# Second-layer tail rework: finer gather signalling for the last group, the final scale-and-residual of twelve blocks moved to TensorE and ScalarE, and a split final store

A Trainium2 kernel in raw Bass, reviewed for correctness before it was run.

## The reference

~~~python
import numpy as np
import jax
import jax.numpy as jnp
def _softmax(x, axis=-1):
    return jax.nn.softmax(x, axis=axis)
def _gelu(x):
    return jax.nn.gelu(x, approximate=True)
def _silu(x):
    return jax.nn.silu(x)
def _sigmoid(x):
    return jax.nn.sigmoid(x)
def _layernorm(x, axis=-1, eps=1e-05):
    m = jnp.mean(x, axis=axis, keepdims=True)
    v = jnp.var(x, axis=axis, keepdims=True)
    return (x - m) / jnp.sqrt(v + eps)
def _scatter_add(tgt, idx, src, axis=0):
    return tgt.at[idx].add(src)
def _segment_sum(src, seg, n):
    return jax.ops.segment_sum(src, seg, n)
kernel_name = 'mk_gnn_preln_d2_gnn_r8_1e8d78'
def setup_inputs(seed: int=0):
    np.random.seed(seed)
    _w = jnp.asarray
    def _rec_inputs():
        import jax
        import jax.numpy as jnp
        _gk = jax.random.key(seed)
        x = -0.0001126 + 1 * jax.random.normal(jax.random.fold_in(_gk, 1), (3750, 256), jnp.float32)
        src = jax.random.randint(jax.random.fold_in(_gk, 2), (120000,), 0, 3750, jnp.int32)
        dst = jnp.minimum((3750 * jax.random.uniform(jax.random.fold_in(_gk, 3), (120000,)) ** 2.0).astype(jnp.int32), 29999)
        _o = jnp.argsort(dst, stable=True)
        src = src[_o]
        dst = dst[_o]
        edge_type_8 = jax.random.randint(jax.random.fold_in(_gk, 12), (120000,), 0, 8, jnp.int32)
        return (x, src, dst, edge_type_8)
    x, src, dst, edge_type_8 = _rec_inputs()
    def _L0_gnn_setup():
        import jax, jax.numpy as jnp
        import numpy as np
        N_NODES = 3750
        N_EDGES = 60000
        IN_FEAT = 256
        OUT_FEAT = 256
        N_RELS = 8
        N_HEADS = 4
        HEAD_DIM = OUT_FEAT // N_HEADS
        LEAKY_SLOPE = 0.2
        key = jax.random.key(seed)
        ks = jax.random.split(key, 8)
        inputs = jax.random.normal(ks[0], (N_NODES, IN_FEAT), dtype=jnp.float32)
        conv_weights = jax.random.normal(ks[1], (N_RELS, N_HEADS, IN_FEAT, HEAD_DIM), dtype=jnp.float32) * (1.0 / np.sqrt(IN_FEAT))
        attn_l = jax.random.normal(ks[2], (N_RELS, N_HEADS, HEAD_DIM), dtype=jnp.float32) * 0.1
        attn_r = jax.random.normal(ks[3], (N_RELS, N_HEADS, HEAD_DIM), dtype=jnp.float32) * 0.1
        h_bias = jax.random.normal(ks[4], (OUT_FEAT,), dtype=jnp.float32) * 0.02
        edge_src = jax.random.randint(ks[5], (N_EDGES,), 0, N_NODES, dtype=jnp.int32)
        edge_dst = jax.random.randint(ks[6], (N_EDGES,), 0, N_NODES, dtype=jnp.int32)
        edge_type = jax.random.randint(ks[7], (N_EDGES,), 0, N_RELS, dtype=jnp.int32)
        return {'inputs': inputs, 'conv_weights': conv_weights, 'attn_l': attn_l, 'attn_r': attn_r, 'h_bias': h_bias, 'edge_src': edge_src, 'edge_dst': edge_dst, 'edge_type': edge_type}
    _L0_gnn_all = _L0_gnn_setup()
    _L0_gnn_in = {k: v for k, v in _L0_gnn_all.items() if k in ('conv_weights', 'attn_l', 'attn_r', 'h_bias')}
    del _L0_gnn_all
    def _L1_gnn_setup():
        import jax, jax.numpy as jnp
        import numpy as np
        N_NODES = 2500
        N_EDGES = 80000
        D = 256
        N_RELS = 8
        N_BASES = 4
        LN_EPS = 1e-05
        key = jax.random.key(seed)
        ks = jax.random.split(key, 8)
        node_feats = jax.random.normal(ks[0], (N_NODES, D), dtype=jnp.float32)
        src = jax.random.randint(ks[1], (N_EDGES,), 0, N_NODES, dtype=jnp.int32)
        dst = jax.random.randint(ks[2], (N_EDGES,), 0, N_NODES, dtype=jnp.int32)
        edge_types = jax.random.randint(ks[3], (N_EDGES,), 0, N_RELS, dtype=jnp.int32)
        basis = jax.random.normal(ks[4], (N_BASES, D, D), dtype=jnp.float32) * (1.0 / np.sqrt(D))
        comp = jax.random.normal(ks[5], (N_RELS, N_BASES), dtype=jnp.float32) * (1.0 / np.sqrt(N_BASES))
        loop_w = jax.random.normal(ks[6], (D, D), dtype=jnp.float32) * (1.0 / np.sqrt(D))
        h_bias = jnp.zeros((D,), dtype=jnp.float32)
        ln_gamma = jnp.ones((D,), dtype=jnp.float32)
        ln_beta = jnp.zeros((D,), dtype=jnp.float32)
        return {'node_feats': node_feats, 'src': src, 'dst': dst, 'edge_types': edge_types, 'basis': basis, 'comp': comp, 'loop_w': loop_w, 'h_bias': h_bias, 'ln_gamma': ln_gamma, 'ln_beta': ln_beta}
    _L1_gnn_all = _L1_gnn_setup()
    _L1_gnn_in = {k: v for k, v in _L1_gnn_all.items() if k in ('basis', 'comp', 'loop_w', 'h_bias', 'ln_gamma', 'ln_beta')}
    del _L1_gnn_all
    return {'x': x, 'src': src, 'dst': dst, 'edge_type_8': edge_type_8, 'L0_gnn_conv_weights': _L0_gnn_in['conv_weights'], 'L0_gnn_attn_l': _L0_gnn_in['attn_l'], 'L0_gnn_attn_r': _L0_gnn_in['attn_r'], 'L0_gnn_h_bias': _L0_gnn_in['h_bias'], 'L1_gnn_basis': _L1_gnn_in['basis'], 'L1_gnn_comp': _L1_gnn_in['comp'], 'L1_gnn_loop_w': _L1_gnn_in['loop_w'], 'L1_gnn_h_bias': _L1_gnn_in['h_bias'], 'L1_gnn_ln_gamma': _L1_gnn_in['ln_gamma'], 'L1_gnn_ln_beta': _L1_gnn_in['ln_beta']}
def reference(x, src, dst, edge_type_8, L0_gnn_conv_weights, L0_gnn_attn_l, L0_gnn_attn_r, L0_gnn_h_bias, L1_gnn_basis, L1_gnn_comp, L1_gnn_loop_w, L1_gnn_h_bias, L1_gnn_ln_gamma, L1_gnn_ln_beta):
    import jax
    import jax.numpy as jnp
    def _L0_gnn_ref(inputs, conv_weights, attn_l, attn_r, h_bias, edge_src, edge_dst, edge_type):
        import jax, jax.numpy as jnp
        import numpy as np
        N_NODES = 3750
        N_EDGES = 60000
        IN_FEAT = 256
        OUT_FEAT = 256
        N_RELS = 8
        N_HEADS = 4
        HEAD_DIM = OUT_FEAT // N_HEADS
        LEAKY_SLOPE = 0.2
        feat_all = jnp.einsum('ni,rhid->rnhd', inputs, conv_weights)
        feat_src_e = feat_all[edge_type, edge_src]
        feat_dst_e = feat_all[edge_type, edge_dst]
        el = jnp.sum(feat_src_e * attn_l[edge_type], axis=-1)
        er = jnp.sum(feat_dst_e * attn_r[edge_type], axis=-1)
        e = jax.nn.leaky_relu(el + er, negative_slope=LEAKY_SLOPE)
        m = jax.ops.segment_max(e, edge_dst, num_segments=N_NODES)
        ex = jnp.exp(e - m[edge_dst])
        denom = jax.ops.segment_sum(ex, edge_dst, num_segments=N_NODES)
        alpha = ex / denom[edge_dst]
        h = jax.ops.segment_sum(alpha[..., None] * feat_src_e, edge_dst, num_segments=N_NODES)
        h = h.reshape(N_NODES, OUT_FEAT) + h_bias
        return h
    def _L1_gnn_ref(node_feats, src, dst, edge_types, basis, comp, loop_w, h_bias, ln_gamma, ln_beta):
        import jax, jax.numpy as jnp
        import numpy as np
        N_NODES = 2500
        N_EDGES = 80000
        D = 256
        N_RELS = 8
        N_BASES = 4
        LN_EPS = 1e-05
        W = jnp.einsum('rb,bio->rio', comp, basis)
        h_all = jnp.einsum('ni,rio->nro', node_feats, W)
        msgs = h_all[src, edge_types]
        agg = jax.ops.segment_sum(msgs, dst, num_segments=node_feats.shape[0])
        rgcn_out = agg + node_feats @ loop_w + h_bias
        h = jax.nn.gelu(rgcn_out + node_feats, approximate=False)
        mu = jnp.mean(h, axis=-1, keepdims=True)
        var = jnp.mean(jnp.square(h - mu), axis=-1, keepdims=True)
        return (h - mu) * jax.lax.rsqrt(var + LN_EPS) * ln_gamma + ln_beta
    h = jnp.maximum(_layernorm(x, axis=-1), 0.0)
    x = x + _L0_gnn_ref(h, L0_gnn_conv_weights, L0_gnn_attn_l, L0_gnn_attn_r, L0_gnn_h_bias, src, dst, edge_type_8)
    h = jnp.maximum(_layernorm(x, axis=-1), 0.0)
    x = x + _L1_gnn_ref(h, src, dst, edge_type_8, L1_gnn_basis, L1_gnn_comp, L1_gnn_loop_w, L1_gnn_h_bias, L1_gnn_ln_gamma, L1_gnn_ln_beta)
    return x
_drawn_inputs = setup_inputs
def setup_inputs(seed=0):
    import zlib
    import numpy as np
    out = dict(_drawn_inputs(seed))
    spreads = {'L1_gnn_h_bias': (0.0, 0.455), 'L1_gnn_ln_gamma': (1.0, 0.2), 'L1_gnn_ln_beta': (0.0, 0.1)}
    factors = {'L0_gnn_h_bias': 2.68}
    for name, (base, spread) in spreads.items():
        noise = np.random.default_rng([zlib.crc32(name.encode()), seed]).standard_normal(out[name].shape)
        drawn = base * np.exp(spread * noise) if base else spread * noise
        out[name] = jnp.asarray(drawn.astype(out[name].dtype))
    for name, factor in factors.items():
        out[name] = (out[name] * factor).astype(out[name].dtype)
    return out
~~~

## The kernel before

This version passed the check below.

Parts that the change does not touch are left out, as marked.

~~~python
from contextlib import ExitStack
import concourse.bass as bass
import numpy as np
from concourse import mybir
N, E, D, NREL, NH, HD = 3750, 120000, 256, 8, 4, 64
NB = 30
TAIL = N - (NB - 1) * 128
PAIRS = (E + NB * 255) // 256
CH = 2 * PAIRS
G = 32
KT = -(-CH // 128)
PAD = KT * 128 - CH
GROUPS = [(PAD, G - PAD)] + [(k, G) for k in range(G, KT * 128, G)]
SLOTS = E // 128 + NB
TWOS = (SLOTS - NB) // 2 * 2
GROUPS1 = [(k, min(G, SLOTS - k)) for k in range(0, SLOTS, G)]
UNITS = [(k, 2) for k in range(0, TWOS, 2)] + [(k, 1) for k in range(TWOS, SLOTS)]
ENT = 2 * NB + 1
ER, EC = 125, 960
PARTS = (slice(0, 112), slice(112, ER))
EP = E + 128
ROW0 = D + NH
FAR = 1048576.0
NEG = -1e30
CUT = 1e31
BIG = float(2.0**100)
F32, I32, BF16, FR = mybir.dt.float32, mybir.dt.int32, mybir.dt.bfloat16, mybir.dt.float32r
UPPER = -4096
ND = 5
CUTS = 15
TURN = 22
ALU = mybir.AluOpType
ACT = mybir.ActivationFunctionType
AX = mybir.AxisListType.X
VE, SE = mybir.EngineType.DVE, mybir.EngineType.Activation
def program(nc, x, src, dst, et, w0, al, ar, hb0, basis, comp, loopw, hb1, gam, bet, out):
    tab0 = nc.dram_tensor("tab0", [NB * 128 * NREL, ROW0], F32).ap()
    tab1 = nc.dram_tensor("tab1", [NB * 128 * NREL, D], F32).ap()
    w1d = [nc.dram_tensor(f"w1d{i}", [128, 2, 2304], F32).ap() for i in range(2)]
    sdst = nc.dram_tensor("sdst", [EP, 1], F32).ap()
    skey = nc.dram_tensor("skey", [EP, 1], F32).ap()
    okey = nc.dram_tensor("okey", [E], F32).ap()
    place = nc.dram_tensor("place", [N, 1], F32).ap()
    dlt = nc.dram_tensor("dlt", [KT * 128, 128], BF16).ap()
    typ = nc.dram_tensor("typ", [KT * 128, 128], BF16).ap()
    qd = nc.dram_tensor("qd", [KT * 128, 127], F32).ap()
    maskd = nc.dram_tensor("maskd", [6, KT, 4, 4, G], F32).ap()
    rtot = nc.dram_tensor("rtot", [ER], F32).ap()
    ctx = ExitStack()
    with ctx:
        def sb(name, shape, dt=F32):
            return ctx.enter_context(nc.sbuf_tensor(name, shape, dt))
        def sem(name):
            return ctx.enter_context(nc.semaphore(name))
        def over(name, shape, dt, at):
            return nc.alloc_sbuf_tensor_at(name, shape, dt, offset=at)[tuple(slice(None) for _ in shape)]
        X = sb("X", [128, NB, D])
        acc_at = nc.sbuf_base
        ACC = sb("ACC", [128, NB * ROW0])
        z_at = nc.sbuf_base
        Z = sb("Z", [128, 2 * G * ROW0])
        FE = Z[:, :].rearrange("p (s k f) -> p s k f", s=2, f=ROW0)
        ST = [Z[:, a:a + 2 * NREL * ROW0].rearrange("p (s r f) -> p s r f", s=2, f=ROW0) for a in (0, G * ROW0)]
        z0 = 2 * NREL * ROW0
        W0 = Z[:, z0:z0 + 4096].rearrange("p (c n) -> p c n", c=2)
        BAS = Z[:, z0 + 4096:z0 + 6144].rearrange("p (c b o) -> p c b o", c=2, b=4)
        PRD = Z[:, z0 + 6144:z0 + 8192]
        oh_at = nc.sbuf_base
        OHZ = sb("OHZ", [128, 2 * G * 128])
        OH = OHZ[:, :].rearrange("p (s k d) -> p s k d", s=2, d=128)
        ERB = ACC[:, 6656:6656 + NB * 32]
        DLB = OHZ[:, G * 128:].bitcast(BF16).rearrange("p (s k e) -> p s k e", s=2, e=128)
        ALR = (OHZ[:, 4800:6848], Z[:, z0 + 4096:z0 + 6144])
        DN, SN, TN, KN, JN = (OHZ[0:ER, EC * i:EC * (i + 1)] for i in range(5))
        TK = OHZ[:, 4800:5824].rearrange("p (t e) -> p t e", e=128)
        TL = OHZ[:, 5824:6848].rearrange("p (t e) -> p t e", e=128)
        H = OHZ[:, 6848:7360].rearrange("p (s f) -> p s f", s=2)
        H1 = OHZ[:, 6144:6912].rearrange("p (s f) -> p s f", s=3)
        MR = OHZ[0:48, 7360:7872].rearrange("p (g h k) -> p g h k", g=4, h=4)
# ... lines 80 to 82 left out
        DL = sb("DL", [128, KT * 128], BF16)
        KI = sb("KI", [128, KT * 128], I32)
        td_at = nc.sbuf_base
        TD = sb("TD", [128, KT, 128])
        TY = TD[:, :, :].rearrange("p t e -> p (t e)").bitcast(BF16).rearrange("p (s c) -> p s c", s=2)
        iob = sb("iob", [128, 128])
        IDX = sb("IDX", [128, 130])
# ... lines 90 to 96 left out
        WH = (over("wh0", [128, 2, 2048], FR, acc_at), over("wh1", [128, 2, 2048], FR, z_at + 4 * 4160))
        WX = (over("wx0", [128, 2, 2048], FR, z_at + 4 * z0 + 32768), over("wx1", [128, 2, 2048], FR, z_at))
        WL = (over("wlh", [128, 2, 256], FR, td_at), over("wlx", [128, 2, 256], FR, td_at + 2048))
        HX = (over("hx0", [128, 2, 2, 256], FR, acc_at + 16384), over("hx1", [128, 2, 2, 256], FR, z_at + 4 * 12480))
        HXA = over("hxa", [128, 2, ND, 256], FR, dl_at)
        ELB = sb("ELB", [128, ND, 32])
        HM = [t[:, a:a + 512].rearrange("p (s f) -> p s f", s=2) for t, a in ((ACC, 5120), (OHZ, 5632))]
        MT = ACC[:, 5632:7680]
# ... lines 105 to 134 left out
        ERM = sb("ERM", [128, 1024])
        HXL = over("hxl", [128, 2, 256], FR, erm_at + 2048)
        TLB = ERM[:, 0:512].bitcast(BF16).rearrange("p (t e) -> p t e", e=128)
        TYB = ERM[:, 512:1024].bitcast(BF16).rearrange("p (t e) -> p t e", e=128)
        LW = [ERM[:, 512 * i:512 * i + 512].rearrange("p (c o) -> p c o", c=2) for i in range(2)]
        ERG = sb("ERG", [128, G // 2, 96], BF16)
        TI = OHZ[:, 1920:2944].bitcast(I32).rearrange("p (t e) -> p t e", e=128)
# ... lines 142 to 148 left out
        TDF = TD[:, :, :].rearrange("p t e -> p (t e)")
# ... lines 150 to 153 left out
        EV = sb("EV", [128, G * 4])
        E2 = sb("E2", [128, G * 4])
        QQ = sb("QQ", [128, 129])
        FW = sb("FW", [128, 128])
        BW = sb("BW", [128, 128])
        MX = sb("MX", [128, 128])
        ZR = sb("ZR", [128, 128])
        EX = sb("EX", [128, 128])
        PK = sb("PK", [128, 2])
        RV = sb("RV", [1, 2, 128])
        MK = sb("MK", [1, 6, 128])
        MA = sb("MA", [128, 6, KT])
        MB = sb("MB", [128, 4, KT])
        MC = sb("MC", [128, 2, KT])
        sf = sb("sf", [1, 128])
        tb = sb("tb", [1, 128])
        CF = sb("CF", [1, 2, 128])
        CC = sb("CC", [128, 2])
# ... lines 172 to 183 left out
        PB = [ctx.enter_context(nc.psum_tensor(f"PB{i}", [128, 512], F32)) for i in range(8)]
# ... lines 185 to 187 left out
        def sort_if_needed(e):
# ... lines 189 to 207 left out
            def piece(i, second):
# ... lines 209 to 231 left out
                if second:
# ... lines 233 to 235 left out
                    e.indirect_dma_start(sdst, at, dcf, None).then_inc(q_p[second], 16)
                    e.indirect_dma_start(skey, at, key, None).then_inc(q_p[second], 16)
                    hold(q_p[second], (i + 1) * 32)
                hold(q_s[second], (i + 1) * 16)
# ... lines 240 to 308 left out
        NG = len(GROUPS)
        full = (NB - 1) * 128
        XS = ((0, 2), (2, 6), (6, 14), (14, 22), (22, NB - 1))
        NORMS = [(0, 2), (2, 6)] + [(a, a + 3) for a in range(6, NB, 3)]
        NPAIR = CH // 2
        NUNIT = len(UNITS)
        FIN = 11
# ... lines 316 to 333 left out
        def units_before(k):
            return sum(a < k for a, n in UNITS)
        def units_of(g):
            k0, n = GROUPS1[g]
            return range(units_before(k0), units_before(k0 + n))
# ... lines 339 to 349 left out
            return 1 if GROUPS[g][1] == G else 4
        def added_in_turn(g):
            return 0 if GROUPS[g][1] <= 8 else 9 if g == NG - 1 else 4
        def cuts(g):
            return (6, 10, 14) if g == NG - 1 else (5, 8, 11)
        def landed(layer, g, k):
            if layer == 0:
                return d_fe[g % 2][0], sum(16 * GROUPS[i][1] for i in range(g % 2, g + 1, 2))
            before = sum(16 * GROUPS[i][1] for i in range(g % 2, NG, 2)) if k == 0 else 0
            return d_fe[g % 2][k], before + sum(16 * max(0, min(8, GROUPS1[i][1] - 8 * k)) for i in range(g % 2, g + 1, 2))
        def alone(b):
            return b % 5 in (0, 2)
        def so_far(b, kind):
            return sum(alone(k) == kind for k in range(b + 1))
        class Order:
            def __init__(self, own):
                self.own, self.count, self.past = own, {}, []
            def of(self, s=None):
                s = s or self.own
                self.count[s.num] = n = self.count.get(s.num, 0) + 1
                self.past = [(s, n), *self.past[:1]]
                return s, 1
            def last(self, k=1):
                return self.past[k - 1]
        def head_rows(n):
            return (lambda t: t.rearrange("p (h k) -> p h k", h=4),
                    lambda t: t.rearrange("p (h k) -> p h k", h=4)[:, :, 0],
                    lambda t: t.rearrange("p (h k) -> p h k", h=4)[:, :, n - 1])
        cgv, g0, m0, fz, fe, fm = (g4[:, i, :] for i in range(6))
        rings = (6, 7, 1, 0), (6, 7, 1, 2, 3)
        def bank(p):
            return PB[rings[0][p % 4] if p < NPAIR else rings[1][(p - NPAIR) % 5]]
        def by_chunk(t):
            return t.rearrange("(t p) -> p t", p=128)
        ctx.enter_context(nc.allow_non_contiguous_dma(reason="columns of at most 125 words"))
        block = ctx.enter_context(nc.Block())
        @block.sync
        def _(sp):
# ... lines 388 to 397 left out
            def load_behind(b):
# ... lines 399 to 411 left out
                if b == 9:
                    sp.dma_start(X[0:TAIL, NB - 1, :], x[full:N, :]).then_inc(d_x[5], 16)
                    sp.wait_ge(s_lw, 1)
                    for i in range(2):
# ... lines 416 to 421 left out
            for layer in range(2):
                to = (tab0, tab1)[layer].rearrange("(b p r) f -> b p r f", p=128, r=NREL)
                for b in range(NB):
# ... lines 425 to 433 left out
                    if layer == 0 and b == ND:
                        sp.wait_ge(s_tl, ND)
                        for k in range(ND):
                            sp.dma_start(to[k][:, :, D:ROW0], ELB[:, k, :].rearrange("p (r h) -> p r h", h=4)).then_inc(d_el, 16)
                    sp.wait_ge(s_ev, 3 * i + 3)
                    sp.wait_ge(s_e0, i + 1)
# ... lines 440 to 442 left out
                    width = D if layer == 1 or late else ROW0
                    sp.dma_start(to[b][:, :, 0:width], ST[layer][:, b % 2, :, 0:width]).then_inc(d_tab[b % 2], 16)
                    if layer == 0:
                        load_behind(b)
# ... lines 447 to 514 left out
                sp.wait_ge(d_lws, 32)
                sp.wait_ge(s_pair, pair_no(NG - 2, G // 4))
                sp.dma_start(WX[1].bitcast(F32), w1d[1][:, :, 0:2048]).then_inc(d_wj[1], 16)
                sp.wait_ge(s_pair, pair_no(NG - 1, 0))
                sp.dma_start(WH[1].bitcast(F32), w1d[0][:, :, 0:2048]).then_inc(d_wj[0], 16)
            for b in range(4, NB - 1, 5):
                sp.wait_ge(s_ap, so_far(b, True))
                sp.wait_ge(s_pl, so_far(b, False))
                sp.dma_start(out[(b - 4) * 128:(b + 1) * 128, :].rearrange("(b p) f -> p b f", p=128),
                             X[:, b - 4:b + 1, :]).then_inc(d_out, 16)
            sp.wait_ge(s_ap, so_far(NB - 1, True))
            sp.wait_ge(s_pl, so_far(NB - 1, False))
            sp.dma_start(out[25 * 128:full, :].rearrange("(b p) f -> p b f", p=128), X[:, 25:NB - 1, :]).then_inc(d_out, 16)
            sp.dma_start(out[full:N, :], X[0:TAIL, NB - 1, :]).then_inc(d_out, 16)
            sp.wait_ge(d_out, 7 * 16)
        @block.gpsimd
        def _(pool):
            o = Order(o_pool)
            pool.memset(IDX[:, :], 0.0).then_inc(*o.of())
            pool.memset(MX[:, :], 0.0).then_inc(*o.of())
            pool.memset(ZR[:, :], 0.0).then_inc(*o.of())
            pool.memset(ones[:, :], 1.0).then_inc(*o.of())
            pool.memset(zer[:, :], 0.0).then_inc(*o.of())
            pool.memset(QQ[:, :], 0.0).then_inc(*o.of())
            pool.memset(sp4[:, :], 0.0).then_inc(*o.of())
            pool.memset(cnp[:, :], 0.0).then_inc(*o.of())
            pool.iota(iob[:, :], [[1, 128]], base=0, channel_multiplier=0,
                      allow_small_or_imprecise_dtypes=True).then_inc(*o.of())
            pool.iota(io30[:, :], [[1, NB]], base=0, channel_multiplier=0,
                      allow_small_or_imprecise_dtypes=True).then_inc(*o.of())
            pool.iota(key16[:, :], [[32, 4], [1, 4]], base=0, channel_multiplier=0,
                      allow_small_or_imprecise_dtypes=True).then_inc(*o.of())
            pool.iota(kid[:, :], [[128, KT]], base=0, channel_multiplier=1,
                      allow_small_or_imprecise_dtypes=True).then_inc(*o.of())
            pool.wait_ge(*o.last())
            pool.affine_select(out=ident[:, :], in_=ident[:, :], compare_op=ALU.not_equal, fill=1.0,
# ... lines 551 to 596 left out
            for t in range(KT):
                at = bass.IndirectOffsetOnAxis(ap=offi[:, t:t + 1], axis=0)
                pool.indirect_dma_start(TD[:, t, :], None, sdst, at).then_inc(d_off, 16)
                pool.indirect_dma_start(TK[:, t, :], None, skey, at).then_inc(d_off, 16)
            relation_weights(1, range(5, NREL))
            def fetch(layer, g, tab, width):
                k0, n = (GROUPS, GROUPS1)[layer][g]
                for k in range(n):
                    if k % 8 == 0 and g >= 2:
                        pool.wait_ge(s_pair, NPAIR + units_before(k0 - 2 * G + k + 8) if layer else
                                     min(pair_no(g - 2, k // 2 + 4), pair_no(g - 1, 0)))
                    at = bass.IndirectOffsetOnAxis(ap=KI[:, k0 + k:k0 + k + 1], axis=0)
                    pool.indirect_dma_start(FE[:, g % 2, k, 0:width], None, tab, at).then_inc(d_fe[g % 2][k // 8 * layer], 16)
            pool.wait_ge(s_mm, 5 * NB)
            pool.wait_ge(s_ev, 3 * NB)
            pool.wait_ge(s_kt, KT)
            pool.wait_ge(d_el, 16 * ND)
            for i in range(2):
                pool.wait_ge(d_tab[i], 16 * NB // 2)
                pool.wait_ge(d_w1[i], 32)
            for g in range(NG):
                fetch(0, g, tab0, ROW0)
            pool.wait_ge(s_es, NG)
            for t in range(KT):
                at = bass.IndirectOffsetOnAxis(ap=offi1[:, t:t + 1], axis=0)
                pool.indirect_dma_start(TD[:, t, :], None, sdst, at).then_inc(d_off, 16)
                pool.indirect_dma_start(ERM[:, 128 * t:128 * t + 128], None, skey, at).then_inc(d_off, 16)
            pool.wait_ge(d_off, 16 * 4 * KT)
            pool.tensor_tensor(TD[:, :, :], TD[:, :, :], lo1[:, :].unsqueeze(2).to_broadcast([128, KT, 128]),
                               ALU.subtract).then_inc(*o.of(s_loc))
            pool.wait_ge(s_kt, KT + 4)
            pool.tensor_copy(KI[:, :], TDF).then_inc(*o.of(s_loc))
# ... lines 629 to 635 left out
            for b in range(NB):
                if not alone(b):
                    pool.wait_ge(s_first, so_far(b, False))
                    pool.tensor_tensor(X[:, b, :], X[:, b, :], ACC[:, ROW0 * b:ROW0 * b + D], ALU.add).then_inc(*o.of(s_pl))
        @block.vector
        def _(dv):
# ... lines 642 to 644 left out
            dv.wait_ge(s_const, 1)
            dv.tensor_copy(idb[:, :], ident[:, :]).then_inc(*o.of())
            dv.tensor_copy(pid[:, 0:1], kid[:, 0:1]).then_inc(*o.of())
            dv.wait_ge(*o.last())
# ... lines 649 to 655 left out
            def norm_scale(a, b, no):
                dv.wait_ge(*o.last())
                dv.tensor_scalar(ve[:, a:b], mv[:, a:b, 1], 1e-5, None, ALU.add).then_inc(*o.of(s_ve))
                dv.wait_ge(s_sd, no)
                dv.reciprocal(rs[:, a:b], sd[:, a:b]).then_inc(*o.of())
                dv.wait_ge(*o.last())
                dv.scalar_tensor_tensor(nmr[:, a:b], mv[:, a:b, 0], -1.0, rs[:, a:b], ALU.mult,
                                        ALU.mult).then_inc(*o.of(s_nm))
            def first_stats(k):
# ... lines 665 to 667 left out
                dv.wait_ge(*o.last())
                dv.bn_aggr(mv[:, k, :], st6[:, k, :]).then_inc(*o.of())
            def first_norm(i):
                a, b = NORMS[i]
# ... lines 672 to 674 left out
            def split(raw, rest, tmp):
                dv.wait_ge(*o.last())
                dv.tensor_scalar(tmp.bitcast(I32), raw.bitcast(I32), UPPER, None, ALU.bitwise_and).then_inc(*o.of(s_wm))
                dv.wait_ge(*o.last())
                dv.tensor_tensor(rest, raw, tmp, ALU.subtract).then_inc(*o.of(s_wx))
            def flat(t):
                return t.rearrange("p c n -> p (c n)")
            def remainder(layer, b):
# ... lines 683 to 692 left out
                dv.wait_ge(*o.last())
                dv.tensor_tensor(hx_of(layer, b, 1), t, HM[layer][:, s, :], ALU.subtract).then_inc(*o.of(s_lo))
            def fold(i):
                a, c, u = i // 4, i // 2 % 2, i % 2
# ... lines 697 to 708 left out
            def split_weights(c, half):
# ... lines 710 to 713 left out
                dv.wait_ge(*o.last())
                dv.tensor_tensor(raw, raw, up, ALU.subtract).then_inc(*o.of(s_ws if half else None))
            def split_loop():
                raw, up = (t.rearrange("p c o -> p (c o)") for t in LW)
# ... lines 718 to 720 left out
                dv.wait_ge(*o.last())
                dv.tensor_tensor(raw, raw, up, ALU.subtract).then_inc(*o.of(s_lw))
            def units_first():
                def on(ins):
# ... lines 725 to 1053 left out
            def attend(g):
# ... lines 1055 to 1086 left out
                L, B = RV[:, 0, 0:R], RV[:, 1, 0:R]
# ... lines 1088 to 1128 left out
                if g:
                    dv.wait_ge(s_ff, g)
                    dv.tensor_scalar(F4[:, :], PB[4][:, 400:404], 1.0, None, ALU.add).then_inc(*o.of())
                dv.wait_ge(s_wt, g + 1)
                dv.tensor_copy(FE[:, s, 0:n, D:ROW0],
                               PB[5][:, 256:256 + R].rearrange("p (h k) -> p k h", h=4)).then_inc(*o.of(s_ef))
# ... lines 1135 to 1191 left out
            def finish(b):
                s = b % 2
                a = ACC[:, ROW0 * b:ROW0 * b + D].rearrange("p (h d) -> p h d", h=4)
                dv.wait_ge(*o.last())
                dv.tensor_scalar(dn4[:, s, :], ACC[:, ROW0 * b + D:ROW0 * (b + 1)], 1e-30, None, ALU.max).then_inc(*o.of())
                dv.wait_ge(*o.last())
                dv.reciprocal(rc4[:, s, :], dn4[:, s, :]).then_inc(*o.of())
# ... lines 1199 to 1207 left out
                dv.wait_ge(*o.last())
                dv.bn_aggr(mv[:, b, :], st6[:, b, :]).then_inc(*o.of())
                norm_scale(b, b + 1, FIN + b)
            for i in range(5):
# ... lines 1212 to 1234 left out
            dv.tensor_copy(shift, rows[:, 3, :]).then_inc(*o.of())
            dv.tensor_copy(gamma, rows[:, 2, :]).then_inc(*o.of())
            dv.wait_ge(*o.last())
            onehot(0)
            onehot(1)
            def own_rest(b):
# ... lines 1241 to 1243 left out
                dv.tensor_scalar(m.bitcast(I32), t.bitcast(I32), UPPER, None, ALU.bitwise_and).then_inc(*o.of(s_hm))
                dv.wait_ge(*o.last())
                dv.tensor_tensor(HXL[:, 1, :], t, m, ALU.subtract).then_inc(*o.of(s_lo))
            def own_product(b):
                a = ACC[:, ROW0 * b:ROW0 * b + D]
                dv.wait_ge(s_mm, 9 * NB + b + 1)
                dv.wait_ge(*o.last())
                dv.tensor_tensor(a, a, PB[4][:, D:2 * D], ALU.add).then_inc(*o.of(s_tl))
            for g in range(len(GROUPS1)):
                for n in (2, 1):
                    units = [u for u in units_of(g) if UNITS[u][1] == n]
                    for i in range(0, len(units), 16):
                        load_units(units[i:i + 16])
                        for u in units[i:i + 16]:
                            add(u, D, NPAIR)
                            if u - units_of(g)[0] == 3 and g:
                                own_product(g - 1)
                            if u - units_of(g)[0] == 7 and g < NB:
                                own_rest(g)
                if g < NB:
                    dv.wait_ge(s_h, 2 * NB + g + 1)
                    dv.tensor_tensor(X[:, g, :], X[:, g, :], shift, ALU.add).then_inc(*o.of())
                if g + 2 < len(GROUPS1):
                    onehot(g + 2)
            def stats(first):
                for b in range(first, first + 10):
                    dv.wait_ge(s_ge, b + 1)
                    dv.wait_ge(*o.last(2))
                    dv.bn_stats(st6[:, b, :], ACC[:, ROW0 * b:ROW0 * b + D]).then_inc(*o.of())
                    dv.wait_ge(*o.last())
                    dv.bn_aggr(mv[:, b, :], st6[:, b, :]).then_inc(*o.of())
            stats(0)
            stats(10)
            dv.wait_ge(s_ge, NB)
            dv.wait_ge(*o.last())
            dv.tensor_scalar(mv[:, 20:NB, 0], sm[:, 0, 20:NB], 1.0 / D, None, ALU.mult).then_inc(*o.of())
            dv.tensor_scalar(sm[:, 1, 20:NB], sm[:, 0, 20:NB], -1.0 / D, None, ALU.mult).then_inc(*o.of(s_nmean))
            norm_scale(0, 10, FIN + NB)
            for first in range(0, NB, 10):
                if first == 0:
                    norm_scale(10, 20, FIN + NB + 1)
                for b in range(first, first + 10):
                    a, r = ACC[:, ROW0 * b:ROW0 * b + D], X[:, b, :]
                    if alone(b):
                        dv.wait_ge(*o.last(2))
                        dv.scalar_tensor_tensor(a, a, mv[:, b, 0:1], gamma, ALU.subtract, ALU.mult).then_inc(*o.of())
                        dv.wait_ge(*o.last())
                        dv.scalar_tensor_tensor(r, a, rs[:, b:b + 1], r, ALU.mult, ALU.add).then_inc(*o.of(s_ap))
                    else:
                        dv.wait_ge(s_id, so_far(b, False))
                        dv.tensor_tensor(a, a, gamma, ALU.mult).then_inc(*o.of(s_first))
                if first == 10:
                    dv.wait_ge(s_sq, 10)
                    dv.wait_ge(*o.last())
                    dv.tensor_scalar(mv[:, 20:NB, 1], mv[:, 20:NB, 1], 1.0 / D, None, ALU.mult).then_inc(*o.of())
                    norm_scale(20, NB, FIN + NB + 2)
        @block.scalar
        def _(ac):
            o = Order(o_act)
            def root(a, b, no):
                ac.wait_ge(s_ve, no)
                ac.activation(sd[:, a:b], ve[:, a:b], ACT.Sqrt).then_inc(*o.of(s_sd))
            def relu(layer, b):
# ... lines 1307 to 1312 left out
                ac.activation(h_of(layer, b), X[:, b, :], ACT.Relu, bias=nmr[:, b:b + 1],
                              scale=rs[:, b:b + 1]).then_inc(*o.of(s_h))
            def upper(layer, b):
                s, i = b % 2, NB * layer + b
                ac.wait_ge(s_hm, i + 1)
                if reuses_hx(layer, b):
                    ac.wait_ge(s_mm, last_product(layer, b - 2))
                ac.activation(hx_of(layer, b, 0), HM[layer][:, s, :], ACT.Copy).then_inc(*o.of(s_hi))
            def columns(layer, b, j):
                s, i = b % 2, NB * layer + b
# ... lines 1323 to 1325 left out
                ac.activation(ST[layer][:, s, 2 * j:2 * j + 2, 0:D], PB[j][:, :].rearrange("p (r f) -> p r f", r=2),
                              ACT.Copy).then_inc(*o.of(s_ev))
            root(0, 2, 1)
            for layer in range(2):
# ... lines 1330 to 1335 left out
                for i in range(2 if layer == 1 else 0):
                    ac.wait_ge(s_pt, KT + i + 3)
                    ac.activation(TDF[:, 512 * i:512 * i + 512], PB[4 + i][:, :], ACT.Copy).then_inc(*o.of(s_kt))
                for j in range(4 if layer == 0 else 0):
                    n = slice(512 * j, 512 * j + 512)
                    for c in range(2):
                        i = 2 * j + c
                        ac.wait_ge(s_wm, i + 1)
                        ac.activation(WH[0][:, c, n], MT[:, 512 * (i % 4):512 * (i % 4) + 512], ACT.Copy).then_inc(*o.of(s_wh))
                    if j in (0, 2):
                        upper(layer, j // 2)
                for b in range(NB):
# ... lines 1348 to 1354 left out
                    if layer == 0 and b == ND - 1:
                        ac.wait_ge(s_wm, 9)
                        ac.activation(weh[:, :, :].rearrange("p c n -> p (c n)"), MT[:, 0:128], ACT.Copy).then_inc(*o.of(s_wh))
                    if layer == 1 and b + 2 < NB:
                        root(b + 2, b + 3, FIN + b + 2)
# ... lines 1360 to 1365 left out
                def turned(g):
# ... lines 1367 to 1369 left out
                    ac.wait_ge(*o.last())
                    ac.activation(d, d, ACT.Relu, bias=ones[:, 0:1], scale=-1.0).then_inc(*o.of(s_tu))
                def stage(g):
                    k0, n = GROUPS[g]
# ... lines 1374 to 1379 left out
                    for q in range(n // 2):
                        ac.activation(ERG[:, q, :].rearrange("p (i r) -> p i r", i=3), ER3[:, :, bass.ds(at[q], 32)],
                                      ACT.Copy).then_inc(*o.of(s_eg if q == n // 2 - 1 else None))
                turned(0)
                ac.wait_ge(s_er, 1)
                ac.wait_ge(s_blk, 1)
                stage(0)
                for g in range(NG):
                    k0, n = GROUPS[g]
                    R = 4 * n
# ... lines 1390 to 1393 left out
                    ac.activation(fe, fz, ACT.Exp).then_inc(*o.of(s_fx))
                    ac.wait_ge(s_zr, g + 1)
                    ac.activation(EX[0:R, :], ZR[0:R, :], ACT.Exp).then_inc(*o.of(s_xr))
                ac.activation(sm[:, 0, 0:1], ones[:, 0:1], ACT.Sqrt).then_inc(*o.of())
                ac.wait_ge(s_oh, batch_no(NG - 1, G))
                for i in range(2):
                    ac.wait_ge(s_pt, KT + i + 1)
                    ac.activation(DL[:, 512 * i:512 * i + 512], PB[2 + i][:, :], ACT.Copy).then_inc(*o.of(s_kt))
            ac.wait_ge(s_pt, KT + 4)
            for b in range(NB):
                if b:
                    ac.wait_ge(s_tr, 2 * NB + b)
                ac.activation(ERM[:, 0:256], X[:, b, :], ACT.Relu, bias=nmr[:, b:b + 1], scale=rs[:, b:b + 1]).then_inc(*o.of(s_h))
                ac.wait_ge(s_hm, 2 * NB + b + 1)
                if b:
                    ac.wait_ge(s_mm, 9 * NB + b)
                ac.activation(HXL[:, 0, :], ERM[:, 256:512], ACT.Copy).then_inc(*o.of(s_hi))
            ac.wait_ge(s_tl, 3 * NB)
            ac.wait_ge(s_add, NPAIR + NUNIT)
            for b in range(NB):
                a = ACC[:, ROW0 * b:ROW0 * b + D]
                if b < 20:
                    ac.activation(a, a, ACT.Gelu).then_inc(*o.of(s_ge))
                else:
                    ac.activation(a, a, ACT.Gelu, accum_out=sm[:, 0, b:b + 1]).then_inc(*o.of(s_ge))
            def scaled(first):
                ac.wait_ge(s_nm, FIN + NB + first // 10)
                for b in range(first, first + 10):
                    a = ACC[:, ROW0 * b:ROW0 * b + D]
                    if not alone(b):
                        ac.activation(a, a, ACT.Identity, bias=nmr[:, b:b + 1], scale=rs[:, b:b + 1]).then_inc(*o.of(s_id))
            root(0, 10, FIN + NB)
            root(10, 20, FIN + NB + 1)
            scaled(0)
            ac.wait_ge(s_nmean, 1)
            for b in range(20, NB):
                if b >= 22:
                    ac.wait_ge(s_sq, b - 21)
                ac.activation(H0[:, b % 2, :], ACC[:, ROW0 * b:ROW0 * b + D], ACT.Square, bias=sm[:, 1, b:b + 1],
                              accum_out=mv[:, b, 1:2]).then_inc(*o.of(s_sq))
            scaled(10)
            root(20, NB, FIN + NB + 2)
            scaled(20)
        @block.tensor
        def _(pe):
            def flip(layer, b):
                s, i = b % 2, NB * layer + b
                pe.wait_ge(s_h, i + 1)
                if b > 1:
                    pe.wait_ge(s_lo, i - 1)
                pe.transpose(PB[6 + s][:, 0:128], h_of(layer, b)[:, 0:128], ident[:, :])
                pe.transpose(PB[6 + s][:, 128:256], h_of(layer, b)[:, 128:256], ident[:, :]).then_inc(s_tr, 1)
            def product(upper, lower, to, parts):
                for i, hx in enumerate((upper, lower)):
                    for c in range(2):
# ... lines 1449 to 1477 left out
            pair = 0
            def weigh(g, k, n, width, slot):
                nonlocal pair
                if 4 <= pair < NPAIR:
# ... lines 1482 to 1491 left out
            for b in range(NB):
# ... lines 1493 to 1503 left out
                if b == CUTS:
                    pe.wait_ge(s_cn, 1)
                    pe.matmul(PB[5][:, 256:288], ones[0:ER, :], cnp[0:ER, 0:32], start=True, stop=True).then_inc(s_cs, 1)
                if b in (CUTS + 2, CUTS + 5):
                    i = (b - CUTS) // 5
                    pe.wait_ge(s_bkc, i + 1)
                    pe.transpose(PB[5][0:KT, 256 + 128 * i:384 + 128 * i], bkc[:, :], ident[:, :]).then_inc(s_bt, 1)
                if 0 <= b - TURN < KT:
                    t = b - TURN
# ... lines 1513 to 1518 left out
                    pe.transpose(PB[5][:, 256:384], TL[:, t, :], ident[:, :])
                    pe.transpose(PB[5][:, 384:512], TK[:, t, :], ident[:, :]).then_inc(s_pt, 1)
            def scores(g, half):
                k0, n = GROUPS[g]
# ... lines 1523 to 1561 left out
            pe.matmul(PB[5][:, 257:256 + KT], MX[:, :], dl[:, 0:KT - 1], start=False, stop=False)
            pe.matmul(PB[5][:, 256:256 + KT], ident[0:1, :], no, start=False, stop=True).then_inc(s_dp, 1)
            pe.wait_ge(s_m, 3)
            pe.matmul(PB[5][:, 264:264 + KT], after, co, start=True, stop=False)
            pe.matmul(PB[5][:, 264:263 + KT], ZR[:, :], co[:, 1:KT], start=False, stop=False)
            pe.matmul(PB[5][:, 264:264 + KT], ident[0:1, :], none, start=False, stop=True).then_inc(s_nx, 1)
            pe.wait_ge(s_m, 4)
            pe.transpose(PB[5][0:48, 384:512], MA[:, :, :].rearrange("p i t -> p (i t)"), ident[:, :]).then_inc(s_mt, 1)
            for half in range(halves(0)):
                scores(0, half)
            select(0)
            pe.wait_ge(s_acc, 1)
            for g in range(NG):
                k0, n = GROUPS[g]
                R = 4 * n
                pe.wait_ge(s_e2, g + 1)
                pe.transpose(PB[4][0:R, 0:128], E2[:, 0:R], ident[:, :]).then_inc(s_et, 1)
                late(g - 1, 4, cuts(g)[0])
                pe.wait_ge(s_pk, g + 1)
                pe.transpose(PB[5][0:1, 0:R], PK[0:R, 0:1], ident[0:R, 0:R])
                pe.transpose(PB[5][0:1, 128:128 + R], PK[0:R, 1:2], ident[0:R, 0:R]).then_inc(s_row, 1)
                late(g - 1, *cuts(g)[0:2])
                pe.wait_ge(s_cf, g + 1)
                pe.matmul(PB[4][0:R, 256:257], CF[:, 0, 0:R], ones[0:1, 0:1], start=True, stop=True)
                pe.matmul(PB[4][0:R, 257:258], CF[:, 1, 0:R], ones[0:1, 0:1], start=True, stop=True).then_inc(s_cc, 1)
                late(g - 1, *cuts(g)[1:3])
                pe.wait_ge(s_xr, g + 1)
                pe.transpose(PB[5][:, 256:256 + R], EX[0:R, :], ident[0:R, 0:R]).then_inc(s_wt, 1)
                if g:
                    pe.wait_ge(s_fm1, g)
                    pe.matmul(PB[4][:, 400:404], OH[0:1, 0, 0, :], fm, start=True, stop=True).then_inc(s_ff, 1)
                late(g - 1, cuts(g)[2], 16)
                if g + 1 < NG:
# ... lines 1595 to 1617 left out
            def own_flip(b):
                pe.wait_ge(s_h, 2 * NB + b + 1)
                pe.wait_ge(s_tl, 2 * NB + b)
                pe.transpose(PB[4][:, 0:128], ERM[:, 0:128], ident[:, :])
                pe.transpose(PB[4][:, 128:256], ERM[:, 128:256], ident[:, :]).then_inc(s_tr, 1)
            def own_product(b):
                if b == 0:
                    pe.wait_ge(d_wj[2], 16)
                    pe.wait_ge(d_wj[3], 16)
                pe.wait_ge(s_hi, 2 * NB + b + 1)
                pe.wait_ge(s_lo, 2 * NB + b + 1)
                product(HXL[:, 0, :], HXL[:, 1, :], PB[4][:, D:2 * D], [lambda c, w=w: w[:, c, :] for w in WL])
            for g in range(len(GROUPS1)):
                pe.wait_ge(s_o1, g + 1)
                for u in units_of(g):
                    k, n = UNITS[u]
                    if k % 8 == 0:
                        pe.wait_ge(*landed(1, g, k % G // 8))
                    weigh(g, k % G, n, D, g % 2)
                    if u - units_of(g)[0] == 3 and g < NB:
                        own_flip(g)
                    if u - units_of(g)[0] == 11 and g < NB:
                        own_product(g)
_INS = ['x', 'src', 'dst', 'edge_type_8', 'L0_gnn_conv_weights', 'L0_gnn_attn_l', 'L0_gnn_attn_r', 'L0_gnn_h_bias',
        'L1_gnn_basis', 'L1_gnn_comp', 'L1_gnn_loop_w', 'L1_gnn_h_bias', 'L1_gnn_ln_gamma', 'L1_gnn_ln_beta']
def kernel(**inputs):
    import concourse.bacc as _bacc
    from concourse.bass_utils import run_bass_kernel_spmd as _run
    nc = _bacc.Bacc("TRN2", target_bir_lowering=False, num_devices=1)
    arrays, args = {}, []
    for name in _INS:
        a = np.asarray(inputs[name])
        if name == 'L0_gnn_conv_weights':
# ... lines 1651 to 1653 left out
        args.append(nc.dram_tensor(f"in_{name}", a.shape, mybir.dt.from_np(a.dtype), kind="ExternalInput").ap())
    o = nc.dram_tensor("out_0", (N, D), F32, kind="ExternalOutput").ap()
# ... lines 1656 to 1659 left out
~~~

## The change

The change shortens the end of the kernel. The last, short gather group of layer 1 is signalled in pieces of four chunks, so that TensorE can start before all seven have landed. For the blocks that the Vector engine finished alone, the scale by `rs` and the residual add become two accumulating matmuls, with `ident` and a diagonal of `rs`, which ScalarE copies from PSUM into `X`. A Gelu table preload, an earlier last `own_product` and a split output store take further latency off the end.

~~~diff
--- before.py
+++ after.py
@@ -355,9 +355,11 @@
         def landed(layer, g, k):
             if layer == 0:
                 return d_fe[g % 2][0], sum(16 * GROUPS[i][1] for i in range(g % 2, g + 1, 2))
             before = sum(16 * GROUPS[i][1] for i in range(g % 2, NG, 2)) if k == 0 else 0
-            return d_fe[g % 2][k], before + sum(16 * max(0, min(8, GROUPS1[i][1] - 8 * k)) for i in range(g % 2, g + 1, 2))
+            return d_fe[g % 2][k], before + sum(16 * (part(i, c) == k) for i in range(g % 2, g + 1, 2) for c in range(GROUPS1[i][1]))
+        def part(g, c):
+            return c // 4 if g == len(GROUPS1) - 1 else c // 8
         def alone(b):
             return b % 5 in (0, 2)
         def so_far(b, kind):
             return sum(alone(k) == kind for k in range(b + 1))
@@ -374,8 +376,9 @@
         def head_rows(n):
             return (lambda t: t.rearrange("p (h k) -> p h k", h=4),
                     lambda t: t.rearrange("p (h k) -> p h k", h=4)[:, :, 0],
                     lambda t: t.rearrange("p (h k) -> p h k", h=4)[:, :, n - 1])
+        diag = FW, BW, MX, ZR
         cgv, g0, m0, fz, fe, fm = (g4[:, i, :] for i in range(6))
         rings = (6, 7, 1, 0), (6, 7, 1, 2, 3)
         def bank(p):
             return PB[rings[0][p % 4] if p < NPAIR else rings[1][(p - NPAIR) % 5]]
@@ -522,12 +525,14 @@
                 sp.wait_ge(s_pl, so_far(b, False))
                 sp.dma_start(out[(b - 4) * 128:(b + 1) * 128, :].rearrange("(b p) f -> p b f", p=128),
                              X[:, b - 4:b + 1, :]).then_inc(d_out, 16)
             sp.wait_ge(s_ap, so_far(NB - 1, True))
+            sp.wait_ge(s_pl, so_far(NB - 3, False))
+            sp.dma_start(out[25 * 128:28 * 128, :].rearrange("(b p) f -> p b f", p=128), X[:, 25:28, :]).then_inc(d_out, 16)
             sp.wait_ge(s_pl, so_far(NB - 1, False))
-            sp.dma_start(out[25 * 128:full, :].rearrange("(b p) f -> p b f", p=128), X[:, 25:NB - 1, :]).then_inc(d_out, 16)
+            sp.dma_start(out[28 * 128:full, :], X[:, NB - 2, :]).then_inc(d_out, 16)
             sp.dma_start(out[full:N, :], X[0:TAIL, NB - 1, :]).then_inc(d_out, 16)
-            sp.wait_ge(d_out, 7 * 16)
+            sp.wait_ge(d_out, 8 * 16)
         @block.gpsimd
         def _(pool):
             o = Order(o_pool)
             pool.memset(IDX[:, :], 0.0).then_inc(*o.of())
@@ -605,9 +610,9 @@
                     if k % 8 == 0 and g >= 2:
                         pool.wait_ge(s_pair, NPAIR + units_before(k0 - 2 * G + k + 8) if layer else
                                      min(pair_no(g - 2, k // 2 + 4), pair_no(g - 1, 0)))
                     at = bass.IndirectOffsetOnAxis(ap=KI[:, k0 + k:k0 + k + 1], axis=0)
-                    pool.indirect_dma_start(FE[:, g % 2, k, 0:width], None, tab, at).then_inc(d_fe[g % 2][k // 8 * layer], 16)
+                    pool.indirect_dma_start(FE[:, g % 2, k, 0:width], None, tab, at).then_inc(d_fe[g % 2][part(g, k) * layer], 16)
             pool.wait_ge(s_mm, 5 * NB)
             pool.wait_ge(s_ev, 3 * NB)
             pool.wait_ge(s_kt, KT)
             pool.wait_ge(d_el, 16 * ND)
@@ -1249,15 +1254,17 @@
                 dv.wait_ge(s_mm, 9 * NB + b + 1)
                 dv.wait_ge(*o.last())
                 dv.tensor_tensor(a, a, PB[4][:, D:2 * D], ALU.add).then_inc(*o.of(s_tl))
             for g in range(len(GROUPS1)):
+                if g == NB:
+                    own_product(g - 1)
                 for n in (2, 1):
                     units = [u for u in units_of(g) if UNITS[u][1] == n]
                     for i in range(0, len(units), 16):
                         load_units(units[i:i + 16])
                         for u in units[i:i + 16]:
                             add(u, D, NPAIR)
-                            if u - units_of(g)[0] == 3 and g:
+                            if u - units_of(g)[0] == 3 and 0 < g < NB:
                                 own_product(g - 1)
                             if u - units_of(g)[0] == 7 and g < NB:
                                 own_rest(g)
                 if g < NB:
@@ -1281,18 +1288,21 @@
             norm_scale(0, 10, FIN + NB)
             for first in range(0, NB, 10):
                 if first == 0:
                     norm_scale(10, 20, FIN + NB + 1)
-                for b in range(first, first + 10):
-                    a, r = ACC[:, ROW0 * b:ROW0 * b + D], X[:, b, :]
-                    if alone(b):
-                        dv.wait_ge(*o.last(2))
-                        dv.scalar_tensor_tensor(a, a, mv[:, b, 0:1], gamma, ALU.subtract, ALU.mult).then_inc(*o.of())
-                        dv.wait_ge(*o.last())
-                        dv.scalar_tensor_tensor(r, a, rs[:, b:b + 1], r, ALU.mult, ALU.add).then_inc(*o.of(s_ap))
-                    else:
-                        dv.wait_ge(s_id, so_far(b, False))
-                        dv.tensor_tensor(a, a, gamma, ALU.mult).then_inc(*o.of(s_first))
+                blocks = range(first, first + 10)
+                for b in (b for b in blocks if alone(b)):
+                    i, a = so_far(b, True) - 1, ACC[:, ROW0 * b:ROW0 * b + D]
+                    dv.wait_ge(*o.last(2))
+                    dv.scalar_tensor_tensor(a, a, mv[:, b, 0:1], gamma, ALU.subtract, ALU.mult).then_inc(*o.of())
+                    if i > 3:
+                        dv.wait_ge(s_wt, NG + i - 3)
+                    dv.wait_ge(*o.last(2))
+                    dv.tensor_scalar(diag[i % 4][:, :], ident[:, :], rs[:, b:b + 1], None, ALU.mult).then_inc(*o.of(s_zr))
+                for b in (b for b in blocks if not alone(b)):
+                    a = ACC[:, ROW0 * b:ROW0 * b + D]
+                    dv.wait_ge(s_id, so_far(b, False))
+                    dv.tensor_tensor(a, a, gamma, ALU.mult).then_inc(*o.of(s_first))
                 if first == 10:
                     dv.wait_ge(s_sq, 10)
                     dv.wait_ge(*o.last())
                     dv.tensor_scalar(mv[:, 20:NB, 1], mv[:, 20:NB, 1], 1.0 / D, None, ALU.mult).then_inc(*o.of())
@@ -1407,8 +1417,9 @@
                 ac.wait_ge(s_hm, 2 * NB + b + 1)
                 if b:
                     ac.wait_ge(s_mm, 9 * NB + b)
                 ac.activation(HXL[:, 0, :], ERM[:, 256:512], ACT.Copy).then_inc(*o.of(s_hi))
+            ac.activation(sm[:, 0, 0:1], ones[:, 0:1], ACT.Gelu).then_inc(*o.of())
             ac.wait_ge(s_tl, 3 * NB)
             ac.wait_ge(s_add, NPAIR + NUNIT)
             for b in range(NB):
                 a = ACC[:, ROW0 * b:ROW0 * b + D]
@@ -1421,8 +1432,14 @@
                 for b in range(first, first + 10):
                     a = ACC[:, ROW0 * b:ROW0 * b + D]
                     if not alone(b):
                         ac.activation(a, a, ACT.Identity, bias=nmr[:, b:b + 1], scale=rs[:, b:b + 1]).then_inc(*o.of(s_id))
+            def taken(first):
+                for b in range(first, first + 10):
+                    if alone(b):
+                        i = so_far(b, True) - 1
+                        ac.wait_ge(s_wt, NG + i + 1)
+                        ac.activation(X[:, b, :], PB[1 + i % 4][:, 0:D], ACT.Copy).then_inc(*o.of(s_ap))
             root(0, 10, FIN + NB)
             root(10, 20, FIN + NB + 1)
             scaled(0)
             ac.wait_ge(s_nmean, 1)
@@ -1430,11 +1447,14 @@
                 if b >= 22:
                     ac.wait_ge(s_sq, b - 21)
                 ac.activation(H0[:, b % 2, :], ACC[:, ROW0 * b:ROW0 * b + D], ACT.Square, bias=sm[:, 1, b:b + 1],
                               accum_out=mv[:, b, 1:2]).then_inc(*o.of(s_sq))
+            taken(0)
             scaled(10)
+            taken(10)
             root(20, NB, FIN + NB + 2)
             scaled(20)
+            taken(20)
         @block.tensor
         def _(pe):
             def flip(layer, b):
                 s, i = b % 2, NB * layer + b
@@ -1630,15 +1650,23 @@
             for g in range(len(GROUPS1)):
                 pe.wait_ge(s_o1, g + 1)
                 for u in units_of(g):
                     k, n = UNITS[u]
-                    if k % 8 == 0:
-                        pe.wait_ge(*landed(1, g, k % G // 8))
+                    if k % G == 0 or part(g, k % G) != part(g, k % G - 1):
+                        pe.wait_ge(*landed(1, g, part(g, k % G)))
                     weigh(g, k % G, n, D, g % 2)
                     if u - units_of(g)[0] == 3 and g < NB:
                         own_flip(g)
                     if u - units_of(g)[0] == 11 and g < NB:
                         own_product(g)
+            for b in (b for b in range(NB) if alone(b)):
+                i = so_far(b, True) - 1
+                to = PB[1 + i % 4][:, 0:D]
+                if i > 3:
+                    pe.wait_ge(s_ap, i - 3)
+                pe.wait_ge(s_zr, NG + i + 1)
+                pe.matmul(to, ident[:, :], X[:, b, :], start=True, stop=False)
+                pe.matmul(to, diag[i % 4][:, :], ACC[:, ROW0 * b:ROW0 * b + D], start=False, stop=True).then_inc(s_wt, 1)
 _INS = ['x', 'src', 'dst', 'edge_type_8', 'L0_gnn_conv_weights', 'L0_gnn_attn_l', 'L0_gnn_attn_r', 'L0_gnn_h_bias',
         'L1_gnn_basis', 'L1_gnn_comp', 'L1_gnn_loop_w', 'L1_gnn_h_bias', 'L1_gnn_ln_gamma', 'L1_gnn_ln_beta']
 def kernel(**inputs):
     import concourse.bacc as _bacc
~~~

## The check

The check is the build for the chip, then a run in the instruction-level simulator with its race detector on. The run must end, and the outputs must be finite and agree with the reference within bounds. The ways it can end:

A. it passes
B. a data race: two accesses to the same memory (SBUF, PSUM or DRAM) that nothing orders, a PSUM bank conflict among them
C. a semaphore race: a wait that different increments can meet, or an increment or clear that is not ordered with a wait and can change what the wait sees
D. deadlock or hang: instructions wait on each other for ever, whether the build finds the cycle, the simulator stops, or the run times out
E. NaN or inf turns up in an output or on the way
F. wrong values: finite, but they differ from the reference by more than the check allows
G. a read of memory that was never written or still holds another tile's data, or an access out of bounds
H. the build refuses the kernel: no space, an operand or instruction that the hardware rules do not allow, or a check of the builder such as low-precision accumulation
I. the chip stops the program with an error

## The review, before the run

Sizes first. `SLOTS` = 937 + 30 = 967, so `GROUPS1` has 31 groups and the last is g = 30 with k0 = 960, n = 7. `NG` is 32 and `TWOS` is 936. `alone(b)` holds for 12 blocks, so i runs 0..11.

**Gather semaphores (least trusted).**
- For g = 30, `part` sends chunks 0..3 to `d_fe[0][0]` and chunks 4..6 to `d_fe[0][1]`. Before the change all seven went to `d_fe[0][0]`. The totals in `landed` agree: `d_fe[0][1]` must reach 15·128 = 1920 for g = 28 and 1968 for g = 30.
- The guard in `fetch` is still `if k % 8 == 0 and g >= 2`. Group 30 therefore waits once, at k = 0, for `NPAIR + units_before(960 - 64 + 8)`, which is `NPAIR + 452`. That proves TensorE has consumed chunks 896..903, the first eight of g = 28.
- TensorE's wait for part 1 of g = 28 (`d_fe[0][1]` ≥ 1920) comes at chunk 904. It follows unit 451 and `own_flip(28)`, so the guard does not cover it.
- Pool may therefore issue chunks 964..966, adding up to 48 to `d_fe[0][1]`, while TensorE has not passed the wait for 1920. The gathers of chunks 904..911 may still be in flight.
- Three late completions could then stand in for three early ones, and TensorE would read a slot still holding a chunk of g = 26.
- The Trainium skill's page "DMA: Bandwidth & Descriptors" says two DMAs in flight on one semaphore can satisfy a wait early, and that the same queue does not order their completion.
- The old code kept this safe because each part's increments were issued only after the same part of g − 2 had been consumed. Chunks 4..6 now signal part 1 under part 0's guard.
- Pool's waits in g = 29 reach only `units_before(896)`, so they do not help. No other visible wait closes the gap.
- The FE data slots themselves are safe. Slots 0..6 were read by units below 904.

**TensorE wait positions.** In full groups `part` changes at 8, 16 and 24, all unit starts. In g = 30 it changes at 4, where units are single. Safe.

**Diagonals.**
- DVE writes `diag[i % 4]` and increments `s_zr` to NG + i + 1, which TensorE waits for.
- Reuse waits for `s_wt` ≥ NG + i − 3, exactly the matmul of i − 4.
- The old readers of FW, BW, MX and ZR finished in layer 0.
- `rs` is waited on inside `norm_scale`. The `a` update precedes the diagonal on the same in-order engine; the kernel relies on the same in-order completion for ERG.

**PSUM.**
- Banks 1..4 were last read by DVE's adds and `own_product`, all before the first new `s_zr` increment.
- Bank reuse waits for `s_ap` ≥ i − 3, the ScalarE read of i − 4.
- Each pair is start then accumulate over the same 256 fp32 columns. Safe.

**X and stores.**
- TensorE reads `X[:, b, :]` before ScalarE overwrites it, ordered by `s_wt`. SP stores after `s_ap`.
- There are 5 + 3 = 8 stores against `8 * 16`.
- `so_far(27, False)` = 16 covers block 26. Blocks 28 and 29 wait for 18.

**Deadlock.**
- `taken(0)` needs i = 0..3, which need no drain.
- `scaled(10)` precedes `taken(10)`, so DVE's `s_id` waits are met.
- `root(20, …)` follows `taken(10)`, whose diagonals DVE writes before `norm_scale(20, …)`. No cycle.

**Moved `own_product(29)`.** TensorE issues its product at unit 11 of g = 29, which has 28 units. `s_tl` still gains 30. Safe.

**Numerics.** `ident·X + diag(rs)·a` equals the old formula in fp32. None of the 12 blocks is the partial tail block. The Gelu preload writes `sm[:, 0, 0:1]`; only columns 20 and up are read.

Chances: A 19%, B 5%, C 68%, D 2%, E 1%, F 2%, G 1%, H 1%, I 1%.

Forecast: C

## The result

The version failed with a semaphore race.

~~~text
SemaphoreRace: Pool (I-7597) increments semaphore 241:d_fe01 from 1920 to 1936 and is not ordered after PE (I-34200)'s wait for it >= 1920, which can be met by Pool (I-7410) (incremented it to 1808), Pool (I-7413) (incremented it to 1824), Pool (I-7416) (incremented it to 1840), Pool (I-7419) (incremented it to 1856), Pool (I-7422) (incremented it to 1872), Pool (I-7425) (incremented it to 1888), Pool (I-7428) (incremented it to 1904), Pool (I-7431) (incremented it to 1920) and also by Pool (I-7413) (incremented it to 1824), Pool (I-7416) (incremented it to 1840), Pool (I-7419) (incremented it to 1856), Pool (I-7422) (incremented it to 1872), Pool (I-7425) (incremented it to 1888), Pool (I-7428) (incremented it to 1904), Pool (I-7431) (incremented it to 1920) and this update: on hardware the wait may pass after either.
~~~

## The repair

A later version passed the same check. Against the failing version:

~~~diff
--- before.py
+++ after.py
@@ -602,19 +602,19 @@
             for t in range(KT):
                 at = bass.IndirectOffsetOnAxis(ap=offi[:, t:t + 1], axis=0)
                 pool.indirect_dma_start(TD[:, t, :], None, sdst, at).then_inc(d_off, 16)
                 pool.indirect_dma_start(TK[:, t, :], None, skey, at).then_inc(d_off, 16)
             relation_weights(1, range(5, NREL))
             def fetch(layer, g, tab, width):
                 k0, n = (GROUPS, GROUPS1)[layer][g]
                 for k in range(n):
                     if k % 8 == 0 and g >= 2:
-                        pool.wait_ge(s_pair, NPAIR + units_before(k0 - 2 * G + k + 8) if layer else
+                        pool.wait_ge(s_pair, NPAIR + units_before(k0 - 2 * G + k + (16 if g == len(GROUPS1) - 1 else 8)) if layer else
                                      min(pair_no(g - 2, k // 2 + 4), pair_no(g - 1, 0)))
                     at = bass.IndirectOffsetOnAxis(ap=KI[:, k0 + k:k0 + k + 1], axis=0)
                     pool.indirect_dma_start(FE[:, g % 2, k, 0:width], None, tab, at).then_inc(d_fe[g % 2][part(g, k) * layer], 16)
             pool.wait_ge(s_mm, 5 * NB)
             pool.wait_ge(s_ev, 3 * NB)
             pool.wait_ge(s_kt, KT)
             pool.wait_ge(d_el, 16 * ND)
             for i in range(2):
                 pool.wait_ge(d_tab[i], 16 * NB // 2)
~~~

## Why

**The fault.** The change moved three of the last gather group's seven chunks onto another semaphore and left Pool's guard as it was. `GROUPS1` has 31 groups. Group 30 holds the seven chunks 960..966.

- `return c // 4 if g == len(GROUPS1) - 1 else c // 8` sends chunks 964..966 of group 30 to `d_fe[0][1]`. Before the change, `k // 8` gave 0 for all seven.
- In `fetch`, `if k % 8 == 0 and g >= 2:` runs only at k = 0 in a group of seven. It waits for `NPAIR + units_before(k0 - 2 * G + k + 8)`, which is `NPAIR + units_before(904)` = `NPAIR + 452`. That covers chunks 896..903, which are part 0 of group 28.
- TensorE waits for part 1 of group 28 at chunk 904, before unit 452. The value in `landed` is 15 even groups times 128, or 1920.

`s_pair` can therefore stand at `NPAIR + 452` while TensorE has not passed its wait for 1920. Between the two lies `own_flip(28)`, called after unit 451, with waits of its own on `s_h` and `s_tl`. In that window Pool may issue chunk 964.

**The message.** `d_fe01` is `d_fe[0][1]`. The eight listed increments, 1808 to 1920, are chunks 904..911. The reported one, 1920 to 1936, is chunk 964.

The instruction numbers agree. The eight gathers are three numbers apart. From I-7431 (chunk 911) to chunk 964 there are 53 gathers, or 159 numbers. Seven Pool waits lie between: at chunks 912 and 920, four in group 29, and one at 960. 7431 + 159 + 7 = 7597.

The wait for 1920 can be met by the eight right increments. It can also be met by seven of them and the late one, here with I-7410 (chunk 904) missing.

**Why the old code passed.** Chunks 960..966 all signalled `d_fe[0][0]`. TensorE's wait on that semaphore for group 28 comes before unit 448, so 452 units done prove it was passed.

**The repair.** For the last group it replaces 8 by 16 in the guard, which then waits for `units_before(912)`, or 456 units. TensorE must have passed the wait at chunk 904 to reach unit 455, so no increment for group 30 can precede it. This is a real ordering and a cure, not a silenced check. The new edge adds no cycle, because TensorE gets through group 28 without group 30. `(… if layer else …)` keeps layer 0 unchanged.

The repair is this one line. The diagonals, the matmuls into `PB[1 + i % 4]`, `taken`, the split store, the moved `own_product` and the Gelu preload stay as they were, and that version passes. They have nothing to do with the failure.

**Not settled.** The tool stops at one update, so chunks 965 and 966 are not reported, though the same guard covers them. The lines of `weigh` that increment `s_pair` are not printed; that TensorE raises it once per unit is inferred. 453 units would also prove the wait passed; that smaller bound was not run. What the later guard costs in time is not shown.

## On a chip

It could do harm: TensorE might multiply an FE slot that still holds a chunk of group 26, giving wrong values with no error. This rests on the Trainium skill's page "DMA: Bandwidth & Descriptors", by which 16 engines finish independently and two DMAs in flight on one semaphore can let a wait pass before the earlier data has landed. Chunk 964 is issued 53 gathers after chunk 911, so one engine would have to lag far behind; nothing shown says how often that happens.

## The review in hindsight

The review was right in letter, semaphore and place. The deciding step was to put Pool's guard and TensorE's wait in the same unit of count: the guard gives `NPAIR + 452`, which "proves TensorE has consumed chunks 896..903", while the wait for 1920 "comes at chunk 904".

It then stated the rule the old code kept, that a part's increments are issued only after the same part of g − 2 was consumed, and saw that chunks 4..6 "now signal part 1 under part 0's guard". It also checked that the guards of group 29 reach only `units_before(896)`, which closed the other way by which the order might have held.

It kept the safety of the slot data apart from the order of the semaphore. Slots 0..6 are indeed free by then, and only the count is ambiguous. Apart from the guard line in `fetch`, the code it called safe is unchanged in the version that passed.

## What to carry to other kernels

When increments move to another semaphore, re-derive every wait that guarded their issue. A guard that frees the data slot need not prove that the consumer has passed its previous wait on the new semaphore. Matching totals are not enough: for each shared semaphore, ask whether the first increment of the next round can come before the last round's wait has passed. Look hardest at short last groups, where a guard under a test such as `k % 8 == 0` may run only once.
